# A change to a kernel

A Trainium2 kernel in raw Bass. Each change is traced through the code before it is run; then its result is given, and at the end why.

## The inputs

From the reference program:

~~~python
kernel_name = 'mk_flamingo_gated_d1_seqx_r8_9b323c'
~~~

The reference program's inputs, by name, type and shape:

~~~text
x: float32 [32, 64, 128]
ctx_1024: float32 [32, 64, 128]
mask_BxS2_bk0: bool [32, 64]
g_xattn: float32 [1]
g_ffn: float32 [1]
L0_xattn_g1: float32 [128]
L0_xattn_b1: float32 [128]
L0_xattn_g2: float32 [128]
L0_xattn_b2: float32 [128]
L0_xattn_Wq: float32 [128, 1024]
L0_xattn_Wkv: float32 [128, 2048]
L0_xattn_Wout: float32 [1024, 128]
L0_ffn_gate_w: float32 [8, 128]
L0_ffn_wi_gate: float32 [8, 512, 128]
L0_ffn_wi_up: float32 [8, 512, 128]
L0_ffn_wo: float32 [8, 128, 512]
~~~

## The kernel

This version passes the check below. Parts that the changes do not touch are left out, as marked.

~~~python
from contextlib import ExitStack
import concourse.bass as bass
from concourse import mybir
F32 = mybir.dt.float32
F32R = mybir.dt.float32r
BF16 = mybir.dt.bfloat16
U32 = mybir.dt.uint32
I32 = mybir.dt.int32
U8 = mybir.dt.uint8
ALU = mybir.AluOpType
ACT = mybir.ActivationFunctionType
AX_X = mybir.AxisListType.X
P = 128
B, S, D = 32, 64, 128
HEADS, DH = 16, 64
EPS = 1e-5
E, F = 8, 512
TOP_K = 2
N = B * S
CAP = max(int(N / E * 1.25), 1)
ROWS = TOP_K * CAP
SLOTS = E * ROWS
SCALE = 1.0 / float(DH) ** 0.5
MASKED = 1e30
GB = 4
NG = B // GB
HALVES = 2 * GB
PAIRS = 4
GT = GB * S
# ... lines 30 to 32 left out
FC = F // P
SC = ROWS // P
NT = N // P
HEADS_OF_SLOT = {2: (0, 3), 3: (3, 6), 4: (6, 9), 5: (9, 12), 6: (12, 14), 7: (14, 16)}
assert ROWS % P == 0 and CAP <= 512 and NG % 2 == 0
def flamingo_block(nc, x, ctx_in, mask, g_xattn, g_ffn, g1, b1, g2, b2, Wq, Wkv, Wout,
                   gate_w, wi_gate, wi_up, wo, out):
    with ExitStack() as ctx:
        def sb(name, shape, dt=F32, scope=ctx):
            return scope.enter_context(nc.sbuf_tensor(name, shape, dt))
        def bank(name):
            return ctx.enter_context(nc.psum_tensor(name, [P, 512], F32))
        def sem(name):
            return ctx.enter_context(nc.semaphore(name))
# ... lines 47 to 49 left out
        y_tokens = nc.dram_tensor("y_tokens", (TOP_K * N, D), F32).ap()
        x1_tokens = nc.dram_tensor("x1_tokens", (N, D), F32).ap()
        ident = sb("ident", [P, P])
        before = sb("before", [P, P], BF16)
# ... lines 54 to 67 left out
        A = sb("A", [P, 2, HEADS, D], F32R)
        Bw = sb("Bw", [P, 2, HEADS, D], F32R)
        tok = sb("tok", [P, 2, GB, D])
        X = sb("X", [P, 2, 2, GB, D], F32R)
        XT = sb("XT", [P, 2, 2, GB, P], F32R)
# ... lines 73 to 76 left out
        mask_u8 = sb("mask_u8", [1, 2, GT], U8)
        mask_g = sb("mask_g", [1, 2, GB, S], BF16)
# ... lines 79 to 110 left out
        row_i = sb("row_i", [P, 2, SC], U32)
        with ExitStack() as first:
            wq_sb = sb("wq_sb", [P, HEADS * DH], F32, first)
            wkv_sb = sb("wkv_sb", [P, 2 * HEADS * DH], F32, first)
            wout_sb = sb("wout_sb", [P, HEADS // 2, D], F32, first)
            gate_sb = sb("gate_sb", [E, D], F32, first)
            w_t = sb("w_t", [P, 3 * HEADS // 2, P], F32, first)
            empty = sb("empty", [P, SC, ROW], F32, first)
        with ExitStack() as second:
# ... lines 120 to 127 stand in the diff
            xe = sb("xe", [P, 2, SC, ROW], F32, third)
            ew = sb("ew", [P, 2, 3, FC, P], F32, third)
            ewt = sb("ewt", [P, 2, 3, 2, FC, P], F32R, third)
            x1_all = sb("x1_all", [P, NT, D], F32, third)
        with ExitStack() as fourth:
            y_pick = sb("y_pick", [P, TOP_K, NT, D], F32, fourth)
            part = sb("part", [P, NT, D], F32, fourth)
            final = sb("final", [P, NT, D], F32, fourth)
        sc_bank = [bank("sc0"), bank("sc1")]
        tr_bank = bank("tr")
        px_bank = bank("pxb")
        q_bank = [bank("q0"), bank("q1")]
        y_bank = bank("yb")
        r_bank = bank("rb")
        setup_banks = [sc_bank[0], sc_bank[1], tr_bank, px_bank, q_bank[0], q_bank[1]]
        in_qkv, in_wout, in_affine, in_small = sem("in_qkv"), sem("in_wout"), sem("in_affine"), sem("in_small")
        in_tok = [sem("in_tok0"), sem("in_tok1")]
        in_resid = [sem("in_resid0"), sem("in_resid1")]
        empty_ready, slots_empty = sem("empty_ready"), sem("slots_empty")
        const_step, consts = sem("const_step"), sem("consts")
        gate_copied, tanh_done = sem("gate_copied"), sem("tanh_done")
        wt_done, wt_copied = sem("wt_done"), sem("wt_copied")
        ab_done, ab_hi, ab_lo = sem("ab_done"), sem("ab_hi"), sem("ab_lo")
        gate_done = sem("gate_done")
        stats_step, rstd_step = sem("stats_step"), sem("rstd_step")
        normed_done, scaled_done, tok_done = sem("normed_done"), sem("scaled_done"), sem("tok_done")
        X_hi, X_lo = sem("X_hi"), sem("X_lo")
        xt_done, xt_hi, xt_lo = sem("xt_done"), sem("xt_hi"), sem("xt_lo")
        q_done, q_hi, q_lo = sem("q_done"), sem("q_hi"), sem("q_lo")
        mask_ready = sem("mask_ready")
        s_done, max_done, exp_done = sem("s_done"), sem("max_done"), sem("exp_done")
        recip_done, norm_done = sem("recip_done"), sem("norm_done")
        tr_done, tr_hi, tr_lo = sem("tr_done"), sem("tr_hi"), sem("tr_lo")
        px_done, px_hi, px_lo = sem("px_done"), sem("px_hi"), sem("px_lo")
        y_done, y_copied, yt_done = sem("y_done"), sem("y_copied"), sem("yt_done")
        x1_done, t_stats_step, t_rstd_step = sem("x1_done"), sem("t_stats_step"), sem("t_rstd_step")
        xn_done, xnt_done, xnt_copied = sem("xn_done"), sem("xnt_done"), sem("xnt_copied")
        logits_done, route_step, place_step = sem("logits_done"), sem("route_step"), sem("place_step")
        gap_done, ratio_done, wts_done = sem("gap_done"), sem("ratio_done"), sem("wts_done")
        onehot_done, pos_done, counts_step = sem("onehot_done"), sem("pos_done"), sem("counts_step")
        slot_done = sem("slot_done")
        x1_stored, in_x1, wts_kept = [sem("x1_stored0"), sem("x1_stored1")], sem("in_x1"), sem("wts_kept")
# ... lines 170 to 180 stand in the diff
        def apart(eng):
            eng.sem_inc(waits_met, 1)
        def schedule(eng, body):
            body(0, 0, False, False, True, True)
            body(1, 1, True, False, True, True)
            with eng.Fori(1, NG // 2 - 1) as it:
                body(it * 2, 0, True, True, True, True)
                body(it * 2 + 1, 1, True, True, True, True)
# ... lines 189 to 202 stand in the diff
        def _(sp):
            def load_tok(n, p):
                sp.dma_start(tok[0:S, p], ctx_in[n * GB:(n + 1) * GB].rearrange("b s d -> s b d")).then_inc(in_tok[p], 16)
                sp.dma_start(tok[S:P, p], x[n * GB:(n + 1) * GB].rearrange("b s d -> s b d")).then_inc(in_tok[p], 16)
                sp.dma_start(mask_u8[:, p], mask[n * GB:(n + 1) * GB].rearrange("b s -> (b s)").unsqueeze(0)
                             ).then_inc(in_tok[p], 16)
            def load_resid(n, p):
                sp.dma_start(x1[:, p], x_flat[n * GT:(n + 1) * GT, :].rearrange("(c p) d -> p c d", p=P)
                             ).then_inc(in_resid[p], 16)
            sp.dma_start(wq_sb[:], Wq).then_inc(in_qkv, 16)
            load_tok(0, 0)
            sp.dma_start(wkv_sb[:], Wkv).then_inc(in_qkv, 16)
            sp.dma_start(wout_sb[:], Wout.rearrange("(c p) e -> p c e", p=P)).then_inc(in_wout, 16)
# ... lines 216 to 218 left out
            sp.wait_ge(empty_ready, 2)
            for e in range(E):
                sp.dma_start(x_slots[e * ROWS:(e + 1) * ROWS, :].rearrange("(c p) d -> p c d", p=P),
                             empty[:]).then_inc(slots_empty, 16)
            for c in range(TOP_K * NT // 4):
                sp.dma_start(y_tokens[c * 512:(c + 1) * 512, :].rearrange("(c p) d -> p c d", p=P),
                             empty[:, 0:4, 0:D]).then_inc(slots_empty, 16)
            for n in range(2, 5):
                sp.wait_ge(xt_done, n - 1)
                sp.wait_ge(X_lo, n - 1)
                load_tok(n, n % 2)
            def store_x1(n, p):
                sp.wait_ge(x1_done, n + 1)
                sp.dma_start(x1_tokens[n * GT:(n + 1) * GT, :].rearrange("(c p) d -> p c d", p=P), x1[:, p]
                             ).then_inc(x1_stored[p], 16)
            for n in range(2, NG):
                p = n % 2
                store_x1(n - 2, p)
                if n + 3 < NG:
                    sp.wait_ge(xt_done, n + 2)
                    sp.wait_ge(X_lo, n + 2)
                    load_tok(n + 3, 1 - p)
                sp.wait_ge(x1_stored[p], n // 2 * 16)
                sp.wait_ge(xn_done, (n - 1) * (TC + 1))
                load_resid(n, p)
                sp.wait_ge(scattered[p], n // 2 * 16 * TC * TOP_K)
                sp.sem_inc(xn_free, 1)
            def load_expert(e, p):
                for j, w in enumerate((wi_gate, wi_up)):
                    sp.dma_start(ew[:, p, j], w[bass.ds(e, 1)].rearrange("o (c p) d -> p (o c) d", p=P)
                                 ).then_inc(in_ew[p], 16)
                sp.dma_start(ew[:, p, 2], wo[bass.ds(e, 1)].rearrange("o d (c f) -> d (o c) f", c=FC)
                             ).then_inc(in_ew[p], 16)
            def load_inputs(e, p):
                sp.dma_start(xe[:, p], x_slots[bass.ds(e * ROWS, ROWS), :].rearrange("(c p) d -> p c d", p=P)
                             ).then_inc(in_xe[p], 16)
            sp.wait_ge(s_done, LAST)
# ... lines 256 to 259 left out
            for p in range(2):
                sp.wait_ge(scattered[p], 16 * TOP_K * NT // 2)
            load_inputs(0, 0)
            load_inputs(1, 1)
            for p in range(2):
# ... lines 265 to 274 stand in the diff
                next_expert(it * 2 + 1, 1)
            sp.wait_ge(y_sent, 16 * SC * E)
            for r in range(4):
                for k in range(TOP_K):
                    row = k * N + r * 512
                    sp.dma_start(y_pick[:, k, 4 * r:4 * r + 4], y_tokens[row:row + 512, :].rearrange(
                        "(c p) d -> p c d", p=P)).then_inc(picked[r], 16)
            for r in range(4):
                sp.wait_ge(final_done, 4 * r + 4)
                sp.dma_start(out_flat[r * 512:(r + 1) * 512, :].rearrange("(c p) d -> p c d", p=P),
                             final[:, 4 * r:4 * r + 4]).then_inc(stored, 16)
            sp.wait_ge(stored, 64)
        @block.gpsimd
        def _(pool):
# ... lines 289 to 292 left out
            for s in (wts_kept, counts_step, y_copied):
                pool.sem_inc(s, 1)
            pool.sem_inc(xn_free, 2)
# ... lines 296 to 326 left out
            pool.sem_inc(consts, 1)
            def ln_rstd(n):
                pool.wait_ge(stats_step, n * 2 * GB + 2 * GB)
                apart(pool)
                pool.tensor_scalar(var_adj[:], moments[:, :, 1], var_scale[:, 0:1], var_eps[:, 0:1],
# ... lines 332 to 362 stand in the diff
            def normalise(u, i):
                pool.wait_ge(recip_done, u + 1)
                pool.tensor_tensor(probs[:, i % 2], probs[:, i % 2],
                                   rsums[:, i % 2].unsqueeze(2).broadcast_to((P, PAIRS, P)), ALU.mult
                                   ).then_inc(norm_done, 1)
            def token_rstd(n):
                pool.wait_ge(t_stats_step, n * 2 * TC + 2 * TC)
                apart(pool)
# ... lines 371 to 373 left out
            def number_tokens(n, p):
                pool.wait_ge(xn_free, n + 1)
                apart(pool)
                pool.tensor_copy(xn[:, p, :, D], token_f[:, bass.ds(n * TC, TC)]).then_inc(xn_done, 1)
            def count_tokens(n):
# ... lines 379 to 385 left out
                pool.tensor_copy(wts_all[:, bass.ds(n * TC, TC), :], wts_g[:]).then_inc(wts_kept, 1)
            def scatter(n, p, k):
# ... lines 388 to 390 left out
                for c in range(TC):
                    i = TOP_K * c + k
                    pool.indirect_dma_start(x_slots, bass.IndirectOffsetOnAxis(slot[:, p, i:i + 1], 0),
                                            xn[:, p, c], None, bounds_check=SLOTS - 1, oob_is_err=False
                                            ).then_inc(scattered[p], 16)
            pool.wait_ge(slots_empty, 16 * (E + TOP_K * NT // 4))
            def group(g, p, y, tail, ln, more):
                for i in range(HALVES):
                    normalise(g * HALVES + i, i)
                    if tail and i == 0:
                        token_rstd(g - 2)
                        number_tokens(g - 2, p)
# ... lines 403 to 412 stand in the diff
                        scatter(g - 2, p, 0)
                    if tail and i == 7:
                        scatter(g - 2, p, 1)
            schedule(pool, group)
            for n in (NG - 2, NG - 1):
                token_rstd(n)
                number_tokens(n, n % 2)
# ... lines 420 to 441 stand in the diff
            act.dma_start(gains[:, 1:2], g_ffn.partition_broadcast(P)).then_inc(in_small, 16)
            act.dma_start(gate_sb[:], gate_w).then_inc(in_small, 16)
            act.wait_ge(in_small, 48)
            act.activation(tanhs[:], gains[:], ACT.Tanh).then_inc(tanh_done, 1)
            for k in range(6):
                act.wait_ge(wt_done, k + 1)
                act.copy(flat(w_t[:, 4 * k:4 * k + 4]), setup_banks[k][:]).then_inc(wt_copied, 1)
# ... lines 449 to 454 stand in the diff
                h0 = 8 * (k % 4 // 2) + k % 2
                dst = (A if k < 4 else Bw)[:, 0, h0:h0 + 7:2]
                act.activation(dst, setup_banks[k % 6][:].rearrange("p (h d) -> p h d", h=4), ACT.Copy,
                               scale=SCALE if k < 4 else 1.0).then_inc(ab_hi, 1)
            for k in range(8):
                ab_round(k)
            xt_round(1, 1, y_bank)
            def q_round(n, p, k):
                act.wait_ge(q_done, n * 8 + k + 1)
                act.copy(q[:, p, 0, :, 2 * k:2 * k + 2, :].rearrange("p b h s -> p h b s"),
                         q_bank[k % 2][:].rearrange("p (h b s) -> p h b s", h=2, b=GB)).then_inc(q_hi, 1)
# ... lines 466 to 476 left out
            def probs_round(v, i, early):
                act.wait_ge(tr_done, v + 1)
                if not early:
                    act.wait_ge(px_done, v - 1)
                act.copy(probs_t[:, i % 2, 0], tr_bank[:]).then_inc(tr_hi, 1)
            def px_round(v, p, i):
                b, hf = divmod(i, 2)
                act.wait_ge(px_done, v + 1)
                act.copy(flat(px[:, p, 0, b, 8 * hf:8 * hf + 8]), px_bank[:]).then_inc(px_hi, 1)
            def copy_y(n):
                act.wait_ge(y_done, n + 1)
                act.copy(flat(yt[:]), y_bank[:, 0:GT]).then_inc(y_copied, 1)
            def copy_xnt(n):
                act.wait_ge(xnt_done, n + 1)
                act.copy(flat(xn_t[:]), r_bank[:, 0:GT]).then_inc(xnt_copied, 1)
# ... lines 492 to 494 left out
            act.wait_ge(slots_empty, 16 * (E + TOP_K * NT // 4))
            def group(g, p, y, tail, ln, more):
                start = isinstance(g, int) and g == 0
                for i in range(HALVES):
                    u = g * HALVES + i
# ... lines 500 to 505 stand in the diff
                        probs_round(u - 1, (i - 1) % 2, start and i < 3)
                    if tail and i == 2:
                        copy_xnt(g - 2)
                    if tail and i == 4:
                        gate_ratio(g - 2)
                    if y and i == 7:
                        copy_y(g - 1)
                    if ln and i == 7:
                        xt_round(g + 2, p, r_bank)
            schedule(act, group)
# ... lines 516 to 552 stand in the diff
                for t, (a, b) in enumerate(((0, 0), (0, 1), (1, 0))):
                    mm = pe.matmul(o, w(a), v(b), start=start and t == 0, stop=stop and t == 2, **kw)
                return mm
            pe.wait_ge(consts, 1)
            pe.wait_ge(in_qkv, 32)
            for k in range(6):
                for j in range(4):
                    c = 4 * k + j
                    src = wq_sb[:, c * P:(c + 1) * P] if c < 8 else wkv_sb[:, (c - 8) * P:(c - 7) * P]
                    mm = pe.transpose(setup_banks[k][:, j * P:(j + 1) * P], src, ident[:])
                mm.then_inc(wt_done, 1)
            def transpose_tok(n, p, dst):
                pe.wait_ge(tok_done, n + 1)
                for b in range(GB):
                    mm = pe.transpose(dst[:, b * P:(b + 1) * P], tok[:, p, b], ident[:])
                mm.then_inc(xt_done, 1)
            transpose_tok(0, 0, r_bank)
            pe.wait_ge(in_small, 48)
            pe.transpose(y_bank[:, 0:E], gate_sb[:], ident[0:E, 0:E]).then_inc(gate_done, 1)
            pe.wait_ge(in_wout, 16)
            pe.wait_ge(wt_copied, 6)
            for k in range(8):
                if k >= 6:
                    pe.wait_ge(ab_lo, k - 5)
                for j in range(4):
# ... lines 578 to 583 left out
                    mm = pe.matmul(setup_banks[k % 6][:, j * P:(j + 1) * P], lhs, rhs, start=True, stop=True)
                mm.then_inc(ab_done, 1)
            def project(n, p, k, fresh=False):
                if not fresh:
                    pe.wait_ge(q_lo, n * 8 + k - 1)
                for h in (2 * k, 2 * k + 1):
                    mm = product(q_bank[k % 2][:, (h % 2) * GT:(h % 2 + 1) * GT], lambda a: A[:, a, h],
                                 lambda b: XT[:, p, b, :, S:P], GT)
                mm.then_inc(q_done, 1)
# ... lines 593 to 598 left out
            def scores(g, p, u, i, early):
                b, hf = divmod(i, 2)
                if i == 0:
                    pe.wait_ge(q_lo, g * 8 + 8)
                    pe.wait_ge(mask_ready, g + 1)
# ... lines 604 to 608 left out
                for j in range(PAIRS):
                    h = 2 * (PAIRS * hf + j)
                    mm = product(s[:, j], lambda a: flat(q[:, p, a, b, h:h + 2]), lambda c: XT[:, p, c, b], P,
                                 start=False, stop=j == PAIRS - 1, skip_group_check=True)
                mm.then_inc(s_done, 1)
            def transpose_probs(v, i, early):
                pe.wait_ge(norm_done, v + 1)
                if not early:
                    pe.wait_ge(tr_lo, v)
                for j in range(PAIRS):
                    mm = pe.transpose(tr_bank[:, j * P:(j + 1) * P], probs[:, i % 2, j], ident[:])
                mm.then_inc(tr_done, 1)
            def mix(v, p, i, early):
                pe.wait_ge(tr_lo, v + 1)
# ... lines 623 to 626 left out
                product(px_bank[:], lambda a: X[:, p, a, i // 2], lambda b: probs_t[:, i % 2, b], 512
                        ).then_inc(px_done, 1)
            mix_group = [0]
            def out_heads(n, p, h0, h1):
                if h0 == 0:
                    pe.wait_ge(px_lo, n * HALVES + HALVES)
                    pe.wait_ge(y_copied, n + 1)
                for h in range(h0, h1):
                    mm = product(y_bank[:, 0:GT], lambda a: Bw[:, a, h], lambda b: px[:, p, b, :, h], GT,
                                 start=h == 0, stop=h == HEADS - 1)
                if h1 == HEADS:
                    mm.then_inc(y_done, 1)
            def transpose_y(n):
                pe.wait_ge(y_copied, n + 2)
                for c in range(TC):
                    mm = pe.transpose(r_bank[:, c * P:(c + 1) * P], yt[:, c], ident[:])
                mm.then_inc(yt_done, 1)
            def transpose_xn(n, p):
                pe.wait_ge(xn_done, n * (TC + 1) + TC + 1)
                for c in range(TC):
                    mm = pe.transpose(r_bank[:, c * P:(c + 1) * P], xn[:, p, c, 0:D], ident[:])
                mm.then_inc(xnt_done, 1)
            def route_logits(n):
                pe.wait_ge(xnt_copied, n + 1)
                for c in range(TC):
                    mm = pe.matmul(r_bank[:, c * E:(c + 1) * E], xn_t[:, c], gate_t[:], start=True, stop=True)
                mm.then_inc(logits_done, 1)
            def positions(n):
                pe.wait_ge(onehot_done, n + 1)
                pe.wait_ge(counts_step, n * TC + 1)
                for c in range(TC):
# ... lines 658 to 662 left out
                    mm = pe.matmul(o, ones[:], counts[:], start=False, stop=True)
                mm.then_inc(pos_done, 1)
# ... lines 665 to 696 left out
            mix(LAST - 2, 1, HALVES - 2, False)
            transpose_probs(LAST - 1, 1, False)
            transpose_xn(NG - 2, 0)
            mix(LAST - 1, 1, HALVES - 1, False)
# ... lines 701 to 773 stand in the diff
                dve.wait_ge(in_tok[p], loads * 48)
                for b in range(GB):
                    dve.bn_stats(stats[:, b], tok[:, p, b]).then_inc(stats_step, 1)
                dve.wait_ge(stats_step, n * 2 * GB + GB)
                if not isinstance(n, int):
                    apart(dve)
                for b in range(GB):
                    dve.bn_aggr(moments[:, b], stats[:, b]).then_inc(stats_step, 1)
            def ln_normalise(n, p):
                dve.wait_ge(rstd_step, n * 2 + 2)
                for b in range(GB):
                    ins = dve.tensor_scalar(tok[:, p, b], tok[:, p, b], moments[:, b, 0:1], rstd[:, b:b + 1],
                                            ALU.subtract, ALU.mult)
                ins.then_inc(normed_done, 1)
            def rest(out_lo, full, hi, wait_for, value, done, scale=None):
                dve.wait_ge(wait_for, value)
                if scale is None:
                    dve.tensor_tensor(out_lo, full, hi.bitcast(F32), ALU.subtract).then_inc(done, 1)
                else:
                    dve.scalar_tensor_tensor(out_lo, full, scale, hi.bitcast(F32), ALU.mult, ALU.subtract
# ... lines 794 to 801 stand in the diff
            dve.tensor_copy(gate_t[:], y_bank[:, 0:E]).then_inc(gate_copied, 1)
            xt_rest(0, 0, r_bank)
            for k in range(8):
                dst = A if k < 4 else Bw
                h0 = 8 * (k % 4 // 2) + k % 2
                rest(dst[:, 1, h0:h0 + 7:2], setup_banks[k % 6][:].rearrange("p (h d) -> p h d", h=4),
                     dst[:, 0, h0:h0 + 7:2], ab_hi, k + 1, ab_lo, SCALE if k < 4 else None)
            xt_rest(1, 1, y_bank)
# ... lines 810 to 834 left out
            def residual(n, p, nh):
                dve.wait_ge(yt_done, n + 1)
                dve.wait_ge(in_resid[p], nh * 16 + 16)
                dve.scalar_tensor_tensor(flat(x1[:, p]), r_bank[:, 0:GT], tanhs[:, 0:1], flat(x1[:, p]),
                                         ALU.mult, ALU.add).then_inc(x1_done, 1)
# ... lines 840 to 846 left out
            def token_norm(n, p):
                dve.wait_ge(t_rstd_step, n * 2 + 2)
                dve.wait_ge(xn_free, n + 1)
                for c in range(TC):
                    dve.tensor_scalar(xn[:, p, c, 0:D], x1[:, p, c], t_moments[:, c, 0:1], t_rstd[:, c:c + 1],
                                      ALU.subtract, ALU.mult).then_inc(xn_done, 1)
            ROUTE = 6
            def route(n):
# ... lines 855 to 864 left out
                dve.tensor_tensor(gap[:], top[:, :, 1], top[:, :, 0], ALU.subtract).then_inc(gap_done, 1)
# ... lines 866 to 873 left out
            def place(n, p):
# ... lines 875 to 893 left out
                dve.tensor_scalar(wts_g[:], wts[:], tanhs[:, 1:2], None, ALU.mult).then_inc(wts_done, 1)
# ... lines 895 to 898 left out
            def group(g, p, y, tail, ln, more):
                start = isinstance(g, int) and g == 0
                gh = g // 2 if isinstance(g, int) else half[0]
                for i in range(HALVES):
# ... lines 903 to 906 left out
                    if not (start and i < 2):
                        px_rest(u - 2, p if i >= 2 else 1 - p, (i - 2) % HALVES)
                    if not (not more and i == 7):
                        row_max(u + 1, i + 1, start and i < 1)
                    if not (start and i < 1):
                        probs_rest(u - 1, i - 1)
                    if tail and i == 0:
                        residual(g - 2, p, gh - 1)
                    if tail and i == 1:
# ... lines 916 to 921 stand in the diff
                        ln_normalise(g + 2, p)
                    if tail and i == 6:
                        place(g - 2, p)
                    if ln and i == 7:
                        xt_rest(g + 2, p, r_bank)
# ... lines 927 to 929 left out
            with dve.Fori(1, NG // 2 - 1) as it:
                half[0] = it
                group(it * 2, 0, True, True, True, True)
                group(it * 2 + 1, 1, True, True, True, True)
            group(NG - 2, 0, True, True, False, True)
            group(NG - 1, 1, True, True, False, False)
            residual(NG - 2, 0, NG // 2 - 1)
            px_rest(LAST - 2, 1, HALVES - 2)
            probs_rest(LAST - 1, 1)
            token_norm(NG - 2, 0)
# ... lines 940 to 979 stand in the diff
                dve.wait_ge(picked[r], 16 * TOP_K)
                for c in range(4 * r, 4 * r + 4):
                    dve.scalar_tensor_tensor(part[:, c], y_pick[:, 0, c], wts_all[:, c, 0:1], x1_all[:, c],
                                             ALU.mult, ALU.add).then_inc(part_done, 1)
                dve.wait_ge(part_done, 4 * r + 4)
                for c in range(4 * r, 4 * r + 4):
                    dve.scalar_tensor_tensor(final[:, c], y_pick[:, 1, c], wts_all[:, c, 1:2], part[:, c],
                                             ALU.mult, ALU.add).then_inc(final_done, 1)
# ... lines 988 to 1006 left out
~~~

## The check

Each version is built for the chip and then run in the instruction-level simulator with its race detector on. The run must end, and the outputs must be finite and agree with the reference within bounds. A version can fail by a data race, a semaphore race, a deadlock, NaN or inf, wrong values, a read of memory that it has not written, or a refusal by the build. The simulator fills memory that was never written with NaN and refuses most reads of bytes that still belong to an earlier tile.

## Change 1, to the kernel above

~~~diff
--- before.py
+++ after.py
@@ -120,8 +120,9 @@
             px = sb("px", [P, 2, 2, GB, HEADS, S], F32R, second)
             q = sb("q", [P, 2, 2, GB, HEADS, S], F32R, second)
         with ExitStack() as third:
-            hid = sb("hid", [P, 2, 2, FC, ROWS], F32R, third)
-            hid_full = sb("hid_full", [P, 2, ROWS], F32, third)
+            hid = sb("hid", [P, TOP_K, 2, FC, CAP], F32R, third)
+            hid_full = sb("hid_full", [P, 4, CAP], F32, third)
+            yet = sb("yet", [P, ROWS], F32, third)
             ye = sb("ye", [P, 2, SC, D], F32, third)
             silu = sb("silu", [P, 2, CAP], F32, third)
             xe_t = sb("xe_t", [P, 2, 2, SC * P], F32R, third)
@@ -170,11 +171,10 @@
         scattered, xn_free = [sem("scattered0"), sem("scattered1")], sem("xn_free")
         in_ew = [sem("in_ew0"), sem("in_ew1")]
         in_xe = [sem("in_xe0"), sem("in_xe1")]
-        ewt_done, ewt_hi, ewt_lo = sem("ewt_done"), sem("ewt_hi"), sem("ewt_lo")
-        xet_done, xet_hi, xet_lo, rows_done = sem("xet_done"), sem("xet_hi"), sem("xet_lo"), sem("rows_done")
+        turned, turned_hi, turned_lo, rows_done = sem("turned"), sem("turned_hi"), sem("turned_lo"), sem("rows_done")
         gu_done, silu_done, hid_done = sem("gu_done"), sem("silu_done"), sem("hid_done")
         hid_hi, hid_lo = sem("hid_hi"), sem("hid_lo")
-        ye_done, ye_copied, ye_free, y_sent = sem("ye_done"), sem("ye_copied"), sem("ye_free"), sem("y_sent")
+        yet_done, yet_copied, ye_done, ye_copied, ye_free, y_sent = sem("yet_done"), sem("yet_copied"), sem("ye_done"), sem("ye_copied"), sem("ye_free"), sem("y_sent")
         waits_met = sem("waits_met")
         picked = [sem(f"picked{r}") for r in range(4)]
         part_done, final_done, stored = sem("part_done"), sem("final_done"), sem("stored")
@@ -189,14 +189,27 @@
             body(NG - 2, 0, True, True, False, True)
             body(NG - 1, 1, True, True, False, False)
         def experts(eng, body):
-            body(0, 0, True, True)
-            with eng.Fori(0, E // 2 - 1) as it:
-                body(it * 2 + 1, 1, False, True)
-                body(it * 2 + 2, 0, False, True)
-            body(E - 1, 1, False, False)
+            body(0, 0, 1)
+            body(1, 1, 2)
+            with eng.Fori(1, E // 2 - 1) as it:
+                body(it * 2, 0, it + 1)
+                body(it * 2 + 1, 1, it + 2)
+            body(E - 2, 0, E // 2)
+            body(E - 1, 1, None)
+        TURNS = 5
+        TURN_AFTER = {1: 0, 3: 1, 4: 2, 5: 3, 6: 4}
+        UNITS = TOP_K * FC
         def flat(ap):
             names = "abcdef"[:ap.ndim - 1]
             return ap.rearrange(f"p {' '.join(names)} -> p ({' '.join(names)})")
+        def turned_into(part, p, j):
+            if j < 3:
+                return flat(ewt[:, p, j, part])
+            return xe_t[:, p, part, 0:512] if j == 3 else xe_t[:, p, part, 512:ROWS]
+        def turn_bank(e, j):
+            if isinstance(e, int) and e == 0:
+                return (sc_bank[0], sc_bank[1], q_bank[0], r_bank, tr_bank)[j]
+            return r_bank if j % 2 else tr_bank
         LAST = NG * HALVES
         block = ctx.enter_context(nc.Block())
         @block.sync
@@ -265,10 +278,9 @@
                 sp.wait_ge(x1_stored[p], NG // 2 * 16)
             sp.dma_start(x1_all[:], x1_tokens.rearrange("(c p) d -> p c d", p=P)).then_inc(in_x1, 16)
             def next_expert(e, p):
-                sp.wait_ge(ewt_done, e * 3 + 3)
+                sp.wait_ge(turned, e * TURNS + TURNS)
                 load_expert(e + 2, p)
                 sp.wait_ge(rows_done, e + 1)
-                sp.wait_ge(xet_done, e * 2 + 2)
                 load_inputs(e + 2, p)
             with sp.Fori(0, E // 2 - 1) as it:
                 next_expert(it * 2, 0)
@@ -332,31 +344,25 @@
                                    ALU.mult, ALU.add).then_inc(rstd_step, 1)
                 pool.wait_ge(rstd_step, n * 2 + 1)
                 pool.tensor_tensor(rstd[:], var_adj[:], minus_half[:], ALU.pow).then_inc(rstd_step, 1)
-            def ln_affine(n, p):
+            def ln_gain(n, p):
                 pool.wait_ge(normed_done, n + 1)
                 pool.tensor_tensor(tok[:, p], tok[:, p], affine[:, 0:1, :].broadcast_to((P, GB, D)),
                                    ALU.mult).then_inc(scaled_done, 1)
+            def ln_shift(n, p):
                 pool.wait_ge(scaled_done, n + 1)
                 pool.tensor_tensor(tok[:, p], tok[:, p], affine[:, 1:2, :].broadcast_to((P, GB, D)),
                                    ALU.add).then_inc(tok_done, 1)
-            def split_tok(n, p, fresh=False):
-                if not fresh:
-                    pool.wait_ge(px_done, (n - 1) * HALVES)
-                pool.wait_ge(tok_done, n + 1)
-                apart(pool)
-                pool.tensor_copy(X[:, p, 0], tok[:, p]).then_inc(X_hi, 1)
+            def split_tok(n, p):
                 pool.wait_ge(X_hi, n + 1)
                 pool.tensor_tensor(X[:, p, 1], tok[:, p], X[:, p, 0].bitcast(F32), ALU.subtract).then_inc(X_lo, 1)
-            def group_mask(n, p):
-                pool.tensor_scalar(mask_g[:, p].rearrange("a b s -> a (b s)"), mask_u8[:, p], MASKED, MASKED,
-                                   ALU.mult, ALU.subtract).then_inc(mask_ready, 1)
             ln_rstd(0)
             pool.wait_ge(in_affine, 4 * 16)
-            ln_affine(0, 0)
+            ln_gain(0, 0)
+            ln_shift(0, 0)
             ln_rstd(1)
-            ln_affine(1, 1)
-            group_mask(0, 0)
-            split_tok(0, 0, fresh=True)
+            ln_gain(1, 1)
+            ln_shift(1, 1)
+            split_tok(0, 0)
             pool.memset(empty[:], 0.0).then_inc(empty_ready, 1)
             pool.wait_ge(empty_ready, 1)
             pool.memset(empty[:, :, D:ROW], EMPTY).then_inc(empty_ready, 1)
@@ -403,10 +409,11 @@
                     if ln and i == 2:
                         ln_rstd(g + 2)
                     if more and i == 3:
-                        group_mask(g + 1, 1 - p)
-                        split_tok(g + 1, 1 - p, fresh=isinstance(g, int) and g == 0)
+                        split_tok(g + 1, 1 - p)
                     if ln and i == 4:
-                        ln_affine(g + 2, p)
+                        ln_gain(g + 2, p)
+                    if ln and i == 5:
+                        ln_shift(g + 2, p)
                     if tail and i == 5:
                         count_tokens(g - 2)
                     if tail and i == 6:
@@ -420,22 +427,36 @@
                 count_tokens(n)
                 scatter(n, n % 2, 0)
                 scatter(n, n % 2, 1)
-            def expert(e, p, first, more):
-                for f in range(FC):
-                    pool.wait_ge(hid_hi, e * FC + f + 1)
-                    pool.tensor_tensor(hid[:, p, 1, f], hid_full[:, f % 2], hid[:, p, 0, f].bitcast(F32),
-                                       ALU.subtract).then_inc(hid_lo, 1)
-                if not first:
-                    pool.wait_ge(y_sent, e * 16 * SC)
-                pool.sem_inc(ye_free, 1)
+            def hidden_rest(e, u):
+                k, f = divmod(u, FC)
+                pool.wait_ge(hid_hi, e * UNITS + u + 1)
+                pool.tensor_tensor(hid[:, k, 1, f], hid_full[:, u % 4], hid[:, k, 0, f].bitcast(F32),
+                                   ALU.subtract).then_inc(hid_lo, 1)
+            def send_rows(e, p, c):
+                pool.indirect_dma_start(y_tokens, bass.IndirectOffsetOnAxis(row_i[:, p, c:c + 1], 0),
+                                        ye[:, p, c], None, bounds_check=TOP_K * N - 1, oob_is_err=False
+                                        ).then_inc(y_sent, 16)
+            def rows_copied(e):
                 pool.wait_ge(rows_done, e + 1)
                 pool.wait_ge(ye_copied, e * 2 + 2)
                 apart(pool)
-                for c in range(SC):
-                    pool.indirect_dma_start(y_tokens, bass.IndirectOffsetOnAxis(row_i[:, p, c:c + 1], 0),
-                                            ye[:, p, c], None, bounds_check=TOP_K * N - 1, oob_is_err=False
-                                            ).then_inc(y_sent, 16)
+            def expert(e, p, number):
+                first = isinstance(e, int) and e == 0
+                if not first:
+                    if not (isinstance(e, int) and e == 1):
+                        pool.wait_ge(y_sent, (e - 1) * 16 * SC)
+                    pool.sem_inc(ye_free, 1)
+                for u in range(UNITS):
+                    hidden_rest(e, u)
+                    if not first and u == FC - 1:
+                        rows_copied(e - 1)
+                    if not first and u >= FC - 1:
+                        send_rows(e - 1, 1 - p, u - FC + 1)
             experts(pool, expert)
+            pool.wait_ge(y_sent, (E - 1) * 16 * SC)
+            rows_copied(E - 1)
+            for c in range(SC):
+                send_rows(E - 1, 1, c)
         @block.scalar
         def _(act):
             act.dma_start(gains[:, 0:1], g_xattn.partition_broadcast(P)).then_inc(in_small, 16)
@@ -449,6 +470,12 @@
             def xt_round(n, p, src):
                 act.wait_ge(xt_done, n + 1)
                 act.copy(flat(XT[:, p, 0]), src[:]).then_inc(xt_hi, 1)
+            def X_round(n, p):
+                if not (isinstance(n, int) and n < 2):
+                    act.wait_ge(px_done, (n - 1) * HALVES)
+                act.wait_ge(tok_done, n + 1)
+                act.copy(X[:, p, 0], tok[:, p]).then_inc(X_hi, 1)
+            X_round(0, 0)
             xt_round(0, 0, r_bank)
             def ab_round(k):
                 act.wait_ge(ab_done, k + 1)
@@ -500,6 +527,8 @@
                     softmax(u, i, start and i < 2)
                     if more:
                         q_round(g + 1, 1 - p, i)
+                    if more and i == 3:
+                        X_round(g + 1, 1 - p)
                     if not (start and i < 2):
                         px_round(u - 2, p if i >= 2 else 1 - p, (i - 2) % HALVES)
                     if not (start and i < 1):
@@ -516,37 +545,45 @@
             px_round(LAST - 2, 1, HALVES - 2)
             probs_round(LAST - 1, 1, False)
             px_round(LAST - 1, 1, HALVES - 1)
-            def weights_round(e, p, j):
-                act.wait_ge(ewt_done, e * 3 + j + 1)
-                act.copy(flat(ewt[:, p, j, 0]), tr_bank[:]).then_inc(ewt_hi, 1)
+            def turn_round(e, p, j):
+                act.wait_ge(turned, e * TURNS + j + 1)
+                dst = turned_into(0, p, j)
+                act.copy(dst, turn_bank(e, j)[:, 0:dst.shape[1]]).then_inc(turned_hi, 1)
             copy_xnt(NG - 2)
             gate_ratio(NG - 2)
             copy_y(NG - 1)
             for j in range(3):
-                weights_round(0, 0, j)
+                turn_round(0, 0, j)
             copy_xnt(NG - 1)
             gate_ratio(NG - 1)
-            def inputs_round(e, p):
-                act.wait_ge(xet_done, e * 2 + 1)
-                act.copy(xe_t[:, p, 0, 0:512], r_bank[:]).then_inc(xet_hi, 1)
-                act.wait_ge(xet_done, e * 2 + 2)
-                act.copy(xe_t[:, p, 0, 512:ROWS], tr_bank[:, 0:ROWS - 512]).then_inc(xet_hi, 1)
-            def hid_round(e, p, f):
-                act.wait_ge(hid_done, e * 2 * FC + 2 * f + 2)
-                act.copy(hid[:, p, 0, f], hid_full[:, f % 2]).then_inc(hid_hi, 1)
-            inputs_round(0, 0)
-            def expert(e, p, first, more):
-                for i in range(2 * FC):
-                    act.wait_ge(gu_done, e * 2 * FC + i + 1)
-                    act.activation(silu[:, i % 2], sc_bank[i % 2][:, 0:CAP], ACT.Silu).then_inc(silu_done, 1)
-                    if i in (2, 4, 6):
-                        hid_round(e, p, i // 2 - 1)
-                        if more:
-                            weights_round(e + 1, 1 - p, i // 2 - 1)
-                hid_round(e, p, FC - 1)
-                if more:
-                    inputs_round(e + 1, 1 - p)
+            turn_round(0, 0, 3)
+            turn_round(0, 0, 4)
+            def hid_round(e, u):
+                k, f = divmod(u, FC)
+                act.wait_ge(hid_done, e * UNITS + u + 1)
+                act.copy(hid[:, k, 0, f], hid_full[:, u % 4]).then_inc(hid_hi, 1)
+            def copy_yet(e, k):
+                act.wait_ge(yet_done, e * TOP_K + k + 1)
+                act.copy(yet[:, k * CAP:(k + 1) * CAP], px_bank[:, 0:CAP]).then_inc(yet_copied, 1)
+            def expert(e, p, number):
+                first = isinstance(e, int) and e == 0
+                for u in range(UNITS):
+                    act.wait_ge(gu_done, e * UNITS + u + 1)
+                    act.activation(silu[:, u % 2], sc_bank[u % 2][:, 0:CAP], ACT.Silu).then_inc(silu_done, 1)
+                    if not (first and u == 0):
+                        if u == 0:
+                            hid_round(e - 1, UNITS - 1)
+                        else:
+                            hid_round(e, u - 1)
+                    if u == 3 and not first:
+                        copy_yet(e - 1, 1)
+                    if u == 6:
+                        copy_yet(e, 0)
+                    if number is not None and u in TURN_AFTER:
+                        turn_round(e + 1, 1 - p, TURN_AFTER[u])
             experts(act, expert)
+            hid_round(E - 1, UNITS - 1)
+            copy_yet(E - 1, 1)
         @block.tensor
         def _(pe):
             def product(o, w, v, n, start=True, stop=True, **kw):
@@ -701,73 +738,72 @@
             route_logits(NG - 2)
             out_heads(NG - 1, 1, 0, HEADS)
             positions(NG - 2)
-            def transpose_weights(e, p, j, loaded):
+            def turn(e, p, j, number):
+                if not (isinstance(e, int) and e == 0):
+                    pe.wait_ge(turned_lo, e * TURNS + j - 1)
                 if j == 0:
-                    pe.wait_ge(in_ew[p], loaded)
-                pe.wait_ge(ewt_lo, e * 3 + j) if not (isinstance(e, int) and e * 3 + j == 0) else pe.wait_ge(tr_lo, LAST)
-                for c in range(FC):
-                    mm = pe.transpose(tr_bank[:, c * P:(c + 1) * P], ew[:, p, j, c], ident[:])
-                mm.then_inc(ewt_done, 1)
-            def transpose_inputs(e, p, loaded):
-                pe.wait_ge(in_xe[p], loaded)
-                pe.wait_ge(ewt_lo, e * 3 + 3)
-                for c in range(SC):
-                    b, o = (r_bank, c) if c < 4 else (tr_bank, 0)
-                    mm = pe.transpose(b[:, o * P:(o + 1) * P], xe[:, p, c, 0:D], ident[:])
-                    if c == 3:
-                        mm.then_inc(xet_done, 1)
-                mm.then_inc(xet_done, 1)
-            transpose_weights(0, 0, 0, 48)
+                    pe.wait_ge(in_ew[p], number * 48)
+                if j == 3:
+                    pe.wait_ge(in_xe[p], number * 16)
+                chunks = (ew[:, p, j, c] for c in range(FC)) if j < 3 else (
+                    xe[:, p, c, 0:D] for c in range((j - 3) * 4, min(SC, (j - 2) * 4)))
+                for c, chunk in enumerate(chunks):
+                    mm = pe.transpose(turn_bank(e, j)[:, c * P:(c + 1) * P], chunk, ident[:])
+                mm.then_inc(turned, 1)
+            turn(0, 0, 0, 1)
             pe.wait_ge(slot_done, NG - 1)
             transpose_y(NG - 1)
-            transpose_weights(0, 0, 1, 48)
+            turn(0, 0, 1, 1)
             transpose_xn(NG - 1, 1)
-            transpose_weights(0, 0, 2, 48)
+            turn(0, 0, 2, 1)
             route_logits(NG - 1)
             positions(NG - 1)
             pe.wait_ge(slot_done, NG)
-            transpose_inputs(0, 0, 16)
-            def expert(e, p, first, more):
-                eh = e // 2 if isinstance(e, int) else expert_half[0]
-                pe.wait_ge(xet_lo, e * 2 + 2)
-                for i in range(2 * FC):
-                    f, k = divmod(i, 2)
-                    if not (first and i < 2):
-                        pe.wait_ge(hid_done, e * 2 * FC + i - 1)
-                    for j, b in enumerate((sc_bank[i % 2], q_bank[i % 2])):
-                        mm = product(b[:, 0:CAP], lambda a: ewt[:, p, j, a, f],
-                                     lambda c: xe_t[:, p, c, k * CAP:(k + 1) * CAP], CAP)
-                    mm.then_inc(gu_done, 1)
-                    if more and i in (1, 3, 5):
-                        transpose_weights(e + 1, 1 - p, i // 2, eh * 48 + 48)
-                if more:
-                    transpose_inputs(e + 1, 1 - p, eh * 16 + 16)
-                pe.wait_ge(hid_lo, (e + 1) * FC)
-                if not first:
+            turn(0, 0, 3, 1)
+            turn(0, 0, 4, 1)
+            def gate_up(e, p, u):
+                k, f = divmod(u, FC)
+                if not (isinstance(e, int) and e == 0 and u < 2):
+                    pe.wait_ge(hid_done, e * UNITS + u - 1)
+                for j, b in enumerate((sc_bank[u % 2], q_bank[u % 2])):
+                    mm = product(b[:, 0:CAP], lambda a: ewt[:, p, j, a, f],
+                                 lambda c: xe_t[:, p, c, k * CAP:(k + 1) * CAP], CAP)
+                mm.then_inc(gu_done, 1)
+            def down(e, p, k):
+                pe.wait_ge(hid_lo, e * UNITS + (k + 1) * FC)
+                if not (isinstance(e, int) and e == 0 and k == 0):
+                    pe.wait_ge(yet_copied, e * TOP_K + k)
+                for f in range(FC):
+                    mm = product(px_bank[:, 0:CAP], lambda a: ewt[:, p, 2, a, f], lambda b: hid[:, k, b, f], CAP,
+                                 start=f == 0, stop=f == FC - 1)
+                mm.then_inc(yet_done, 1)
+            def turn_back(e):
+                pe.wait_ge(yet_copied, e * TOP_K + 2)
+                if not (isinstance(e, int) and e == 0):
                     pe.wait_ge(ye_copied, e * 2)
                 for c in range(SC):
-                    b, o = (y_bank, c) if c < 4 else (px_bank, 0)
-                    for f in range(FC):
-                        mm = product(b[:, o * P:(o + 1) * P], lambda a: hid[:, p, a, f, c * P:(c + 1) * P],
-                                     lambda w: ewt[:, p, 2, w, f], P, start=f == 0, stop=f == FC - 1)
+                    b, o = (y_bank, c) if c < 4 else (px_bank, 3)
+                    mm = pe.transpose(b[:, o * P:(o + 1) * P], yet[:, c * P:(c + 1) * P], ident[:])
                     if c == 3:
                         mm.then_inc(ye_done, 1)
                 mm.then_inc(ye_done, 1)
-            expert_half = [0]
-            def with_half(e, p, first, more):
-                expert_half[0] = half_of(e, p)
-                expert(e, p, first, more)
-            loop = [None]
-            def half_of(e, p):
-                if isinstance(e, int):
-                    return (e + 1) // 2
-                return loop[0] + 1
-            with_half(0, 0, True, True)
-            with pe.Fori(0, E // 2 - 1) as it:
-                loop[0] = it
-                with_half(it * 2 + 1, 1, False, True)
-                with_half(it * 2 + 2, 0, False, True)
-            with_half(E - 1, 1, False, False)
+            def expert(e, p, number):
+                first = isinstance(e, int) and e == 0
+                for u in range(UNITS):
+                    if u == 0:
+                        pe.wait_ge(turned_lo, e * TURNS + TURNS)
+                    gate_up(e, p, u)
+                    if u == 1 and not first:
+                        down(e - 1, 1 - p, 1)
+                    if u == 3 and not first:
+                        turn_back(e - 1)
+                    if u == 5:
+                        down(e, p, 0)
+                    if number is not None and u in TURN_AFTER:
+                        turn(e + 1, 1 - p, TURN_AFTER[u], number)
+            experts(pe, expert)
+            down(E - 1, 1, 1)
+            turn_back(E - 1)
         @block.vector
         def _(dve):
             def ln_stats(n, p, loads):
@@ -794,8 +830,12 @@
                                              ).then_inc(done, 1)
             def xt_rest(n, p, src):
                 rest(flat(XT[:, p, 1]), src[:], flat(XT[:, p, 0]), xt_hi, n + 1, xt_lo)
+            def group_mask(n, p):
+                dve.tensor_scalar(mask_g[:, p].rearrange("a b s -> a (b s)"), mask_u8[:, p], MASKED, MASKED,
+                                  ALU.mult, ALU.subtract).then_inc(mask_ready, 1)
             ln_stats(0, 0, 1)
             ln_normalise(0, 0)
+            group_mask(0, 0)
             ln_stats(1, 1, 1)
             ln_normalise(1, 1)
             dve.wait_ge(gate_done, 1)
@@ -916,6 +956,8 @@
                         token_norm(g - 2, p)
                     if ln and i == 2:
                         ln_stats(g + 2, p, gh + 2)
+                    if more and i == 5:
+                        group_mask(g + 1, 1 - p)
                     if tail and i == 3:
                         route(g - 2)
                     if ln and i == 4:
@@ -940,40 +982,43 @@
             px_rest(LAST - 1, 1, HALVES - 1)
             route(NG - 2)
             place(NG - 2, 0)
-            def weights_rest(e, p, j):
-                rest(flat(ewt[:, p, j, 1]), tr_bank[:], flat(ewt[:, p, j, 0]), ewt_hi, e * 3 + j + 1, ewt_lo)
-            weights_rest(0, 0, 0)
+            def turn_rest(e, p, j):
+                dst, hi = turned_into(1, p, j), turned_into(0, p, j)
+                rest(dst, turn_bank(e, j)[:, 0:dst.shape[1]], hi, turned_hi, e * TURNS + j + 1, turned_lo)
+            turn_rest(0, 0, 0)
             residual(NG - 1, 1, NG // 2 - 1)
-            weights_rest(0, 0, 1)
+            turn_rest(0, 0, 1)
             token_norm(NG - 1, 1)
-            weights_rest(0, 0, 2)
+            turn_rest(0, 0, 2)
             route(NG - 1)
             place(NG - 1, 1)
-            def inputs_rest(e, p):
-                rest(xe_t[:, p, 1, 0:512], r_bank[:], xe_t[:, p, 0, 0:512], xet_hi, e * 2 + 1, xet_lo)
-                rest(xe_t[:, p, 1, 512:ROWS], tr_bank[:, 0:ROWS - 512], xe_t[:, p, 0, 512:ROWS],
-                     xet_hi, e * 2 + 2, xet_lo)
-            inputs_rest(0, 0)
-            def expert(e, p, first, more):
-                for i in range(2 * FC):
-                    f, k = divmod(i, 2)
-                    dve.wait_ge(silu_done, e * 2 * FC + i + 1)
-                    if k == 0 and not (first and f < 2):
-                        dve.wait_ge(hid_lo, e * FC + f - 1)
-                    dve.tensor_tensor(hid_full[:, f % 2, k * CAP:(k + 1) * CAP], silu[:, i % 2],
-                                      q_bank[i % 2][:, 0:CAP], ALU.mult).then_inc(hid_done, 1)
-                    if more and i in (2, 4, 6):
-                        weights_rest(e + 1, 1 - p, i // 2 - 1)
-                if more:
-                    inputs_rest(e + 1, 1 - p)
+            turn_rest(0, 0, 3)
+            turn_rest(0, 0, 4)
+            def copy_rows(e, p):
+                dve.wait_ge(ye_done, e * 2 + 1)
+                dve.tensor_copy(flat(ye[:, p, 0:4]), y_bank[:]).then_inc(ye_copied, 1)
+                dve.wait_ge(ye_done, e * 2 + 2)
+                dve.tensor_copy(ye[:, p, 4], px_bank[:, 3 * P:4 * P]).then_inc(ye_copied, 1)
+            def expert(e, p, number):
+                first = isinstance(e, int) and e == 0
+                for u in range(UNITS):
+                    dve.wait_ge(silu_done, e * UNITS + u + 1)
+                    if not (first and u < 4):
+                        dve.wait_ge(hid_lo, e * UNITS + u - 3)
+                    dve.tensor_tensor(hid_full[:, u % 4], silu[:, u % 2], q_bank[u % 2][:, 0:CAP], ALU.mult
+                                      ).then_inc(hid_done, 1)
+                    if u == 4 and not first:
+                        if not (isinstance(e, int) and e == 1):
+                            dve.wait_ge(ye_free, e - 1)
+                        copy_rows(e - 1, 1 - p)
+                    if number is not None and u in TURN_AFTER:
+                        turn_rest(e + 1, 1 - p, TURN_AFTER[u])
                 if not first:
                     dve.wait_ge(ye_free, e)
                 dve.tensor_tensor(row_i[:, p], xe[:, p, :, D], row_offset[:], ALU.add).then_inc(rows_done, 1)
-                dve.wait_ge(ye_done, e * 2 + 1)
-                dve.tensor_copy(flat(ye[:, p, 0:4]), y_bank[:]).then_inc(ye_copied, 1)
-                dve.wait_ge(ye_done, e * 2 + 2)
-                dve.tensor_copy(ye[:, p, 4], px_bank[:, 0:D]).then_inc(ye_copied, 1)
             experts(dve, expert)
+            dve.wait_ge(ye_free, E - 1)
+            copy_rows(E - 1, 1)
             dve.wait_ge(in_x1, 16)
             dve.wait_ge(wts_kept, NG + 1)
             for r in range(4):
~~~

### Trace

1. Hunks in the diff's order.
- SBUF: `hid` becomes `[P, TOP_K, 2, FC, CAP]`, `hid_full` `[P, 4, CAP]`, and `yet` `[P, ROWS]` is new.
- Semaphores: `turned*` replaces `ewt_*` and `xet_*`; `yet_done` and `yet_copied` are added.
- `experts` is re-split; `turned_into` and `turn_bank` are new.
- SP `next_expert` waits on `turned`.
- Pool: `ln_affine` is split in two, `group_mask` and the high half of `split_tok` leave, and experts become 8 units with row sends one expert late.
- ACT: gains `X_round`, `turn_round`, `copy_yet`.
- PE: `turn`, `gate_up`, `down` (into `px_bank`), `turn_back` (into `y_bank` and `px_bank` columns 384 to 511).
- DVE: gains `group_mask` (prologue, and `i == 5`), `turn_rest`, `copy_rows`.

2. Constants: CAP = 320, ROWS = 640, SC = 5, FC = 4, UNITS = 8, NG = 8, HALVES = 8. Space per partition: `hid` goes from 40960 to 20480 bytes, `hid_full` stays at 5120, `yet` adds 2560. The total shrinks, so space closes.

3. Is `X_round` ordered with the mixes? For n = 2 it waits `px_done` 8, the end of group 0, the previous user of that X slot. In group 1 at `i == 3`, ACT has already passed `px_round` for v = 8, which waits 9, so no cycle appears. It reads `tok` after `tok_done` n + 1, and `ln_shift(n)` has run by `i == 5` of group n - 2. Pool's `split_tok` waits `X_hi` n + 1, so `X_lo` implies the ACT read has finished, and the `tok` reload behind `X_lo` stays ordered with it. Closed.

4. Can the prologue block? Pool's `split_tok(0, 0)` now waits for ACT, which reaches `X_round(0, 0)` after six `wt_done` copies. Those need `consts` and `in_qkv`, neither of which stands behind `split_tok`. SP sits at `empty_ready` 2 only after its printed loads; lines 216 to 218 are left out. No cycle shows in the printed lines.

5. Who orders the moved `group_mask`? On DVE it reads `mask_u8[:, p]` and writes `mask_g[:, p]`. The data has arrived: `ln_stats` on the same engine waited `in_tok[p], loads * 48`, and each load of three DMAs adds 48. For group g + 1 that wait came in group g - 1, or in the prologue. Read-after-write closes.

6. Is the reload of `mask_u8` held until that read is finished? The writer is `load_tok`, whose third DMA is `sp.dma_start(mask_u8[:, p], ...)`. The early loads stand behind `sp.wait_ge(xt_done, n - 1)` and `sp.wait_ge(X_lo, n - 1)`; the later ones stand behind `xt_done, n + 2` and `X_lo, n + 2`. None waits on `mask_ready`. Before the change, pool issued `group_mask(g + 1, 1 - p)` directly before `split_tok`, so `X_lo` stood after the mask read on one in-order engine. After it, the reader sits on DVE at `i == 5` while `X_lo` is raised by pool at `i == 3`.

7. First trips by hand. `load_tok(2, 0)` waits `X_lo` 1. Pool's `split_tok(0, 0)` follows `ln_rstd(1)`, which waits `stats_step` from DVE's `ln_stats(1, 1, 1)`, issued after `group_mask(0, 0)`. That trip has a chain. `load_tok(3, 1)` waits `xt_done` 2, met in setup, and `X_lo` 2, raised by pool in group 0 at `i == 3`. It then overwrites `mask_u8[:, 1]` with group 3's mask. DVE reads group 1's mask from the same bytes in `group_mask(1, 1)`, in group 0 at `i == 5`.

8. Could some other wait make `X_lo` 2 follow that DVE read? Pool at `i == 3` has passed `recip_done` 4, for unit 3; DVE's mask read is two units later. ACT's `X_round(1, 1)` waits only `tok_done` 2, already met, behind unit 3's softmax and `q_round`. PE's `xt_done` 2 belongs to setup. None needs DVE's fifth step. SP has no wait between `X_lo` and the DMA. The read and the DMA write are unordered, and the DMA can run first.

9. A middle trip: SP at n = 4 waits `x1_done` 3 (DVE, group 4, `i == 0`), `xt_done` 6 (token group 5, transposed in group 3), `X_lo` 6 (pool, group 4, `i == 3`), then loads `mask_u8[:, 1]` for group 7. DVE reads group 5's mask from `mask_u8[:, 1]` in group 4 at `i == 5`. The hazard is the same. At the last, group 6 masks for group 7, with no later load into that slot.

10. Expert phase, cycle question. In expert 1, ACT's `hid_round(0, 7)` at u = 0 lets pool raise `hid_lo` 8, PE's `down(0, 0, 1)` runs at u = 1, ACT's `copy_yet(0, 1)` at u = 3, then `turn_back(0)` and DVE's `copy_rows(0, 0)` at u = 4. `ye_free` is 1 before DVE's row addition of expert 1. No cycle.

11. `px_bank` now holds the `yet` product in columns 0 to 319 and the fifth transposed chunk in 384 to 511. DVE's read, `ye[:, p, 4], px_bank[:, 3 * P:4 * P]`, comes after unit 4's product. PE's `down(e, p, 0)` at u = 5 waits `hid_lo` e·8 + 4 and `yet_copied` e·2; the preceding `gate_up` waits `hid_done` e·8 + 4, which is unit 3. The `turn` issued at u = 4 waits only for turn 0's `turned_lo`. Nothing waits `ye_copied`. For e = 1 a TensorE write can meet a VectorE read in one bank. The Trainium skill's PSUM page says disjoint columns of the same bank and quadrant still collide. This is a second unordered pair.

12. Remaining sites. `hid_full` slot u % 4 is reused after `hid_lo` e·8 + u - 3, which is unit u - 4: closed. Turn banks alternate `tr_bank` and `r_bank` with `turned_lo` e·5 + j - 1, covering the user two turns back: closed. `xe` is reloaded after `rows_done` and `turned`: closed.

13. Ranking: the `mask_u8` reload against DVE's mask read comes first, in group 0, and no printed line orders it on any schedule. The `px_bank` conflict follows in the expert phase. Wrong mask values could result, but the race detector should report the unordered pair first. The forecast is a data race.

Verdict before the run: it fails with a data race (chance of passing: 4 in 100).

### Result

The version failed with a data race.

~~~text
RaceCondition: Single-core race (core 0)
READ(mask_u8) without proper synchronization with prior op WRITE(mask_u8) that updates in_tok1 to 96, but this READ only waited on in_tok1 >= 48. The prior op is SDMA packets on HWDGE queue of SP (qSPDynamicHW) engines 0 (#32 on engine 0).
Prior Instruction I-89 :  SP DMACopy out=[dt.uint8@mask_u8_set+256:[[512, 1], [1, 256]]] in=[dt.uint8@in_mask_BxS2_bk0_dram_set+768:[[256, 1], [1, 256]]] queue=qSPDynamicHW mode=Copy oob_is_err=True cce_op=AluOpType.bypass single_packet=False ant_dge_precooked=True  update:S[in_tok1]+=16
Current Instruction I-5335 : DVE TensorScalarPtr out=[dt.bfloat16@mask_g_set+256:[[512, 1], [1, 256]]] in=[dt.uint8@mask_u8_set+256:[[512, 1], [1, 256]], 1000000000000000000000000000000, 1000000000000000000000000000000] op0=AluOpType.mult reverse0=False op1=AluOpType.subtract reverse1=False apply_transpose=False is_tensor_scalar_addr=False is_scalar_tensor_tensor=False is_tensor_tensor_scan=False negate_second_output=False  update:S[mask_ready]++1
~~~

## Trying a fix

Step 7: `load_tok(3, 1)` raises `in_tok1` to 96 and overwrites bytes that DVE's `group_mask(1, 1)` reads after waiting only for 48. Step 11's `px_bank` pair is open too. The smaller `hid` likely also moves early-loaded `ew` from `q` down into live `px`.

~~~diff
--- before.py
+++ after.py
@@ -128,6 +128,6 @@
             xe_t = sb("xe_t", [P, 2, 2, SC * P], F32R, third)
             xe = sb("xe", [P, 2, SC, ROW], F32, third)
+            ewt = sb("ewt", [P, 2, 3, 2, FC, P], F32R, third)
             ew = sb("ew", [P, 2, 3, FC, P], F32, third)
-            ewt = sb("ewt", [P, 2, 3, 2, FC, P], F32R, third)
             x1_all = sb("x1_all", [P, NT, D], F32, third)
         with ExitStack() as fourth:
@@ -240,4 +240,5 @@
                 sp.wait_ge(xt_done, n - 1)
                 sp.wait_ge(X_lo, n - 1)
+                sp.wait_ge(mask_ready, n - 1)
                 load_tok(n, n % 2)
             def store_x1(n, p):
@@ -251,4 +252,5 @@
                     sp.wait_ge(xt_done, n + 2)
                     sp.wait_ge(X_lo, n + 2)
+                    sp.wait_ge(mask_ready, n + 2)
                     load_tok(n + 3, 1 - p)
                 sp.wait_ge(x1_stored[p], n // 2 * 16)
@@ -772,4 +774,6 @@
             def down(e, p, k):
                 pe.wait_ge(hid_lo, e * UNITS + (k + 1) * FC)
+                if k == 0 and not (isinstance(e, int) and e == 0):
+                    pe.wait_ge(ye_copied, e * 2)
                 if not (isinstance(e, int) and e == 0 and k == 0):
                     pe.wait_ge(yet_copied, e * TOP_K + k)
~~~

Each reload now follows the mask read of the group two earlier; the next `ln_stats` needing it comes a group later, so no cycle. `down(e, p, 0)` waits for `copy_rows(e - 1)`, whose unit 4 product and `turn_back` precede it on PE. With `ewt` first, `ew` starts near byte 75800, inside `q`, which `s_done` LAST frees; `ewt` is first written after `out_heads(NG - 1)`. The space total is unchanged. Left-out lines around the early expert load are the main risk. Chance of passing: 85 in 100.

The patched version passed the check.

The run confirms that the patched version passes, though it was not run on a chip. The `mask_ready` waits cure the reported race and the change stays whole. With them, the loads from `load_tok(3, 1)` on wait for the mask read at `i == 5` as well as for `X_lo` at `i == 3`. No run tested the `ye_copied` wait or the `ewt`/`ew` swap alone, so neither is proven; the byte offset and the early `ew` load rest on left-out lines.

## Why change 1 failed

A reload that another engine than the reader issues must be ordered after the buffer's last read, by a wait or a chain of waits; the code and the message give this rule. Before the change, Pool issued `group_mask` directly before `split_tok`, so `X_lo` followed the mask read. A chip could be harmed too: the Trainium skill's overview page calls unsynchronised concurrent access to the same memory a real hazard, and a group could take the mask of a later group.

The trace in hindsight. The forecast was right. Steps 6 to 8 decided it. Step 8's use of `recip_done` rests on left-out lines; the message bears out the missing order.

Step 12 is right that the turn banks are closed, but its reason, "covering the user two turns back", misses j = 0. Five turns per expert put j = 4 and the next j = 0 both on `tr_bank`, one turn apart. The wait `turned_lo, e * TURNS + TURNS` at `u == 0` closes it.

Step 11's "Nothing waits `ye_copied`" is too wide: `turn_back` and `rows_copied` do, though neither guards `down(e, p, 0)`. That conflict was never reported by a run; the patched version adds `pe.wait_ge(ye_copied, e * 2)`.

Step 2 checked only the total and missed what the shrink moves. With `hid` halved, `ew` starts about 51,000 bytes into its scope instead of about 69,000. If the closed scopes share a base, it then falls inside the 65,536 bytes that `px` held. SP's last printed wait before the left-out lines 256 to 259, where the first weight loads probably stand, is `s_done, LAST`, which does not cover the last reads of `px`. This is a likely further fault, shown by no run; the patched version puts `ewt` ahead of `ew`, which moves `ew` past that range again.

To carry over. When a read of a double-buffered input moves to another engine, check that some wait before the reload, directly or through a chain, still follows that read; a count that once covered it by program order no longer does.
